# A change to a kernel

A Trainium2 kernel in raw Bass. Each change is traced through the code before it is run; then its result is given, and at the end why.

## The inputs

The reference program's inputs, by name, type and shape:

~~~text
x: float32 [2, 1024, 256]
cond_256: float32 [2, 64]
mask_SxS_bk1: bool [1024, 1024]
L0_cond_rms_w: float32 [256]
L0_cond_wg_W: float32 [256, 8]
L0_cond_wg_b: float32 [8]
L0_cond_gg_W: float32 [64, 8]
L0_cond_gg_b: float32 [8]
L0_cond_W1: float32 [8, 256, 512]
L0_cond_b1: float32 [8, 512]
L0_cond_W2: float32 [8, 512, 512]
L0_cond_b2: float32 [8, 512]
L0_cond_W3: float32 [8, 512, 256]
L0_cond_b3: float32 [8, 256]
L0_attn_Wqkv: float32 [256, 768]
L0_attn_bqkv: float32 [768]
L0_attn_Wg: float32 [256, 682]
L0_attn_bg: float32 [682]
L0_attn_Wu: float32 [256, 682]
L0_attn_bu: float32 [682]
L0_attn_Wd: float32 [682, 256]
L0_attn_bd: float32 [256]
L0_attn_g1: float32 [256]
L0_attn_b1: float32 [256]
L0_attn_g2: float32 [256]
L0_attn_b2: float32 [256]
L0_cond2_Wq: float32 [256, 256]
L0_cond2_Wk: float32 [256, 256]
L0_cond2_Wv: float32 [256, 256]
L0_cond2_Wo: float32 [256, 256]
L0_cond2_rms_scale: float32 [256]
L0_cond2_Wc: float32 [512, 64]
L0_cond2_bc: float32 [512]
L0_ffn_gate_w: float32 [16, 256]
L0_ffn_w_gate: float32 [16, 256, 128]
L0_ffn_w_up: float32 [16, 256, 128]
L0_ffn_w_down: float32 [16, 128, 256]
L0_ffn_sw_gate: float32 [256, 128]
L0_ffn_sw_up: float32 [256, 128]
L0_ffn_sw_down: float32 [128, 256]
~~~

## The kernel

This version passes the check below. Parts that the changes do not touch are left out, as marked.

~~~python
from contextlib import ExitStack
import concourse.bass as bass
from concourse import mybir
ALU = mybir.AluOpType
ACT = mybir.ActivationFunctionType
F32 = mybir.dt.float32
F32R = mybir.dt.float32r
BF16 = mybir.dt.bfloat16
I32 = mybir.dt.int32
U32 = mybir.dt.uint32
U8 = mybir.dt.uint8
AX = mybir.AxisListType
P = 128
GT = 512
ET = 256
# ... lines 16 to 19 left out
        self.eng, self.sem, self.base, self.k = eng, sem, 0, 0
# ... lines 21 to 27 left out
def adaln_block(nc, d, out):
    T, D = d["x"].shape
    B = d["cond"].shape[0]
    S = T // B
    C = d["cond"].shape[1]
    NT, KC, G = T // P, D // P, T // GT
    TG = GT // P
    NB = NT // B
    E1, _, M1 = d["W1"].shape
# ... lines 37 to 47 left out
    with ExitStack() as ctx:
        def sem(name):
            return ctx.enter_context(nc.semaphore(name))
        def sb(name, shape, dt=F32):
            return ctx.enter_context(nc.sbuf_tensor(name, shape, dt))
# ... lines 53 to 55 left out
        act_hi = sb("act_hi", [P, KC, T], F32R)
        act_lo = sb("act_lo", [P, KC, T], F32R)
        actT = (act_hi, act_lo)
        y = sb("y", [P, NT, D])
        TILES = 2 * T // ET + 2 * (E1 - 2) + 2
        LONG = (TILES + T // ET) * ET
        x_rows = nc.dram_tensor("x_rows", [LONG, D], F32, kind="Internal").ap()
        y_rows = nc.dram_tensor("y_rows", [LONG, D], F32, kind="Internal").ap()
        top2 = sb("top2", [P, NT, 8])
        place = sb("place", [P, NT, 2], U32)
        tiles = sb("tiles", [P, 3, E1], I32)
        dve_chain = Chain(None, sem("dve_chain"))
        turned, hi_done, lo_done = sem("tr_turned"), sem("tr_hi"), sem("tr_lo")
        turns_done = [0]
        gate_sems = []
        x_tok = d["x"].rearrange("(i p) d -> p i d", p=P)
        def norm_rows(chain, act_req, act_ack, n_done, var_ap, tmp, eps, scale=1.0):
            chain.link(chain.eng.tensor_scalar(tmp, var_ap, scale, eps, ALU.mult, ALU.add))
# ... lines 74 to 80 stand in the diff
            loaded, tok_in, w_in = [sem(f"g1_xT{g}") for g in range(G)], sem("g1_x"), sem("g1_w")
            idn, flat, flat_out = sem("g1_ident"), sem("g1_flat"), sem("g1_flatout")
            wready, asplit = sem("g1_wready"), sem("g1_split")
            sq, logit, cbias = sem("g1_sq"), sem("g1_logit"), sem("g1_cbias")
            filled, selected, ranked, placed, scattered = (sem(f"g1_{x}") for x in (
                "filled", "selected", "ranked", "placed", "scattered"))
            root_in, root, ein, eout = sem("g1_rootin"), sem("g1_root"), sem("g1_ein"), sem("g1_eout")
            with ExitStack() as st:
                def sbl(name, shape, dt=F32):
                    return st.enter_context(nc.sbuf_tensor(name, shape, dt))
                xT = sbl("g1_xTraw", [P, KC, T])
                xk = sbl("g1_xtok", [P, NT, D])
                junk = sbl("g1_junk", [P, D])
                lgT = sbl("g1_lgT", [E1, T])
                wg = sbl("g1_wg", [P, KC, E1])
                rw = sbl("g1_rw", [P, KC])
                wgh, wgl = sbl("g1_wgh", [P, KC, E1], F32R), sbl("g1_wgl", [P, KC, E1], F32R)
                bia, bib = sbl("g1_ba", [P, E1]), sbl("g1_bb", [P, E1])
                gg = sbl("g1_gg", [C, E1])
                cT, cTb = sbl("g1_cT", [C, B]), sbl("g1_cTb", [C, B, P])
# ... lines 101 to 110 left out
                thr, tri8 = sbl("g1_thr", [P, T // ET]), sbl("g1_tri8", [P, E1, E1])
                cmp_, nt, bt = sbl("g1_cmp", [P, E1, T // ET]), sbl("g1_nt", [P, E1]), sbl("g1_bt", [P, E1])
                pf = sbl("g1_pf", [P, NT, 2])
                ones, tri = sbl("g1_ones", [P, P], BF16), sbl("g1_tri", [P, P], BF16)
                zero = sbl("g1_zero", [P, D])
                block = st.enter_context(nc.Block())
                @block.sync
                def _(sp):
                    sp.dma_start(wg[:, :, :], d["wg_W"].rearrange("(k p) e -> p k e", p=P)).then_inc(w_in, 16)
                    sp.dma_start(rw[:, :], d["rms_w_cols"]).then_inc(w_in, 16)
                    sp.dma_start(bia[:, :], d["wg_b"].partition_broadcast(P)).then_inc(w_in, 16)
                    sp.dma_start(bib[:, :], d["gg_b"].partition_broadcast(P)).then_inc(w_in, 16)
                    sp.dma_start(gg[:, :], d["gg_W"]).then_inc(w_in, 16)
                    sp.dma_start(cT[:, :], d["condT"]).then_inc(w_in, 16)
                    for g in range(G):
                        sp.dma_start(xT[:, :, g * GT:(g + 1) * GT],
                                     d["xT"].rearrange("(k p) t -> p k t", p=P)[:, :, g * GT:(g + 1) * GT]).then_inc(loaded[g], 16)
                    sp.wait_ge(idn, 8)
                    rows = x_rows[0:TILES * ET, :].rearrange("(p n) d -> p n d", p=P)
                    part = TILES * ET // P // 4
                    for n in range(4):
# ... lines 132 to 137 stand in the diff
                    pool.wait_ge(idn, 1)
                    pool.affine_select(out=ident[:, :], in_=ident[:, :], compare_op=ALU.not_equal, fill=1.0,
                                       base=0, pattern=[[-1, P]], channel_multiplier=1).then_inc(idn, 1)
                    pool.iota(io[:, :], pattern=[[1, E1]], base=0, channel_multiplier=0,
                              allow_small_or_imprecise_dtypes=True).then_inc(idn, 1)
                    pool.iota(thr[:, :], pattern=[[ET, T // ET]], base=0, channel_multiplier=0,
                              allow_small_or_imprecise_dtypes=True).then_inc(idn, 1)
                    pool.memset(ones[:, :], 1.0).then_inc(idn, 1)
                    pool.memset(tri[:, :], 1.0).then_inc(idn, 1)
                    pool.memset(tri8[:, :, :], 1.0).then_inc(idn, 1)
                    pool.memset(zero[:, :], 0.0).then_inc(idn, 1)
                    pool.wait_ge(idn, 8)
                    pool.affine_select(out=tri[:, :], in_=tri[:, :], compare_op=ALU.is_gt, fill=0.0,
                                       base=0, pattern=[[1, P]], channel_multiplier=-1).then_inc(idn, 1)
                    pool.affine_select(out=tri8[:, :, :], in_=tri8[:, :, :], compare_op=ALU.is_gt, fill=0.0,
                                       base=0, pattern=[[1, E1], [-1, E1]], channel_multiplier=0).then_inc(idn, 1)
                    pool.wait_ge(filled, 16 * 4)
                    pool.wait_ge(placed, 1)
                    pool.wait_ge(tok_in, 16)
                    for i in range(NT):
                        for n in range(2):
                            pool.indirect_dma_start(
                                out=x_rows, out_offset=bass.IndirectOffsetOnAxis(ap=place[:, i, n:n + 1], axis=0),
                                in_=xk[:, i, :], in_offset=None).then_inc(scattered, 16)
                    pool.wait_ge(scattered, 16 * 2 * NT)
                @block.scalar
                def _(act):
                    act.dma_start(xk[:, :, :], x_tok).then_inc(tok_in, 16)
                    act.wait_ge(tok_in, 16)
                    for i in range(NT):
                        if i:
                            act.wait_ge(sq, i)
                        act.activation(junk[:, :], xk[:, i, :], ACT.Square,
                                       accum_out=ss[:, i:i + 1]).then_inc(sq, 1)
                    for g in range(G):
                        act.wait_ge(flat, g + 1)
                        act.activation(lgT[:, g * GT:(g + 1) * GT], ps[3 + g][0:E1, :], ACT.Copy).then_inc(flat_out, 1)
                    act.wait_ge(root_in, 1)
                    act.activation(r[:, :], r[:, :], ACT.Sqrt).then_inc(root, 1)
                    act.wait_ge(ein, 1)
                    act.activation(w8[:, :, :], z[:, :, :], ACT.Exp).then_inc(eout, 1)
                @block.vector
                def _(dve):
                    ch = dve_chain.on(dve)
# ... lines 182 to 186 left out
                    dve.tensor_copy(cTb[:, :, :], cT[:, :].unsqueeze(2).to_broadcast([C, B, P])).then_inc(wready, 1)
# ... lines 188 to 197 left out
                    ch.link(dve.tensor_tensor(bb[:, :, :], ps[1][:, 0:B * E1].rearrange("p (b e) -> p b e", b=B),
                                              bia[:, :].unsqueeze(1).to_broadcast([P, B, E1]), ALU.add))
                    dve.wait_ge(logit, 1)
                    ch.link(dve.tensor_tensor(z[:, :, :], ps[0][:, 0:NT * E1].rearrange("p (i e) -> p i e", i=NT),
                                              r[:, :].unsqueeze(2).to_broadcast([P, NT, E1]), ALU.mult))
                    for b in range(B):
                        ch.link(dve.tensor_tensor(z[:, b * NB:(b + 1) * NB, :], z[:, b * NB:(b + 1) * NB, :],
                                                  bb[:, b, :].unsqueeze(1).to_broadcast([P, NB, E1]), ALU.add))
                    ch.link(dve.tensor_reduce(mx[:, :], z[:, :, :], AX.X, ALU.max))
                    dve.tensor_tensor(z[:, :, :], z[:, :, :], mx[:, :].unsqueeze(2).to_broadcast([P, NT, E1]),
# ... lines 208 to 211 left out
                    ch.link(dve.tensor_tensor(w8[:, :, :], w8[:, :, :],
                                              sm[:, :].unsqueeze(2).to_broadcast([P, NT, E1]), ALU.mult))
# ... lines 214 to 222 left out
                    for n in range(2):
                        ch.link(dve.tensor_tensor(oh[n][:, :, :], io[:, :].unsqueeze(1).to_broadcast([P, NT, E1]),
# ... lines 225 to 230 left out
                    ch.link(dve.tensor_tensor(cmp_[:, :, :], cnt[:, :].unsqueeze(2).to_broadcast([P, E1, T // ET]),
                                              thr[:, :].unsqueeze(1).to_broadcast([P, E1, T // ET]), ALU.is_gt))
                    ch.link(dve.tensor_reduce(nt[:, :], cmp_[:, :, :], AX.X, ALU.add))
                    ch.link(dve.tensor_scalar(nt[:, :], nt[:, :], 2.0, None, ALU.max))
                    ch.link(dve.tensor_tensor(tri8[:, :, :], tri8[:, :, :],
                                              nt[:, :].unsqueeze(1).to_broadcast([P, E1, E1]), ALU.mult))
                    ch.link(dve.tensor_reduce(bt[:, :], tri8[:, :, :], AX.X, ALU.add))
                    ch.link(dve.tensor_copy(tiles[:, 0, :], nt[:, :]))
                    ch.link(dve.tensor_copy(tiles[:, 1, :], bt[:, :]))
                    ch.link(dve.tensor_reduce(sm[:, 0:1], nt[:, :], AX.X, ALU.add))
                    ch.link(dve.tensor_scalar(tiles[:, 2, 0:1], sm[:, 0:1], -1.0, float(LONG // ET - 1),
                                              ALU.mult, ALU.add))
                    ch.link(dve.tensor_scalar(bt[:, :], bt[:, :], float(ET), float(ET), ALU.mult, ALU.add))
                    ch.link(dve.tensor_tensor(pos[:, :, :], ps[2][:, 0:NT * E1].rearrange("p (i e) -> p i e", i=NT),
                                              bt[:, :].unsqueeze(1).to_broadcast([P, NT, E1]), ALU.add))
# ... lines 246 to 248 left out
                    dve.tensor_copy(place[:, :, :], pf[:, :, :]).then_inc(placed, 1)
# ... lines 250 to 273 left out
                        pe.matmul(ps[2][:, k * E1:NT * E1], ones[:, :],
                                  sel[:, 0:NT - k, :].rearrange("p i e -> p (i e)"), start=False, stop=k == NT - 1)
                    pe.matmul(ps[2][:, NT * E1:(NT + 1) * E1], ones[:, :], selsum[:, :],
                              start=False, stop=True, skip_group_check=True).then_inc(ranked, 1)
        O2, O3 = KC * M1, KC * M1 + MC * M1
        NW = O3 + MC * D
        PARTS = ((0, O2, KC), (O2, O3, MC), (O3, NW, MC))
        def expert1_loader(raw, rawb, rawb3, win):
            def load_weights(sp, e):
                for n, (name, (o, o_end, c)) in enumerate(zip(("W1", "W2", "W3"), PARTS)):
                    src = d[name].rearrange("e (c p) n -> p e c n", p=P)[:, bass.ds(e, 1), :, :]
                    sp.dma_start(raw[:, o:o_end].rearrange("p (a c n) -> p a c n", a=1, c=c), src).then_inc(win[n], 16)
                    if n == 0:
                        for m in range(2):
                            sp.dma_start(rawb[:, m:m + 1, :], d[f"b{m + 1}_cols"][:, bass.ds(e, 1), :]).then_inc(win[n], 16)
                    if n == 2:
# ... lines 290 to 301 stand in the diff
            assert TT * D == GT and 2 * ET == GT and KC * ET == GT
            with ExitStack() as st:
                def sbl(name, shape, dt=F32):
                    return st.enter_context(nc.sbuf_tensor(name, shape, dt))
                w = [[sbl(f"e1_w{p}{h}", [P, NW], F32R) for h in "hl"] for p in range(2)]
                h1 = [sbl(f"e1_h1{h}", [P, MC, ET], F32R) for h in "hl"]
# ... lines 308 to 314 stand in the diff
                def experts(eng, between, step):
                    def turn(t, last):
                        for par in range(2):
                            e = bass.ds(2 * t + par, 1)
                            count = eng.value_load(tiles[0:1, 0, e], min_val=2, max_val=T // ET)
                            first = eng.value_load(tiles[0:1, 1, e], min_val=0, max_val=TILES - 3)
                            step(first, par, 1 - par, (t, par, last))
                            between(t, par, last)
                            with eng.Fori(1, count) as i:
                                step(first + i, par, par, None)
                    with eng.Fori(0, E1 // 2 - 1) as t:
                        turn(t, False)
                    turn(E1 // 2 - 1, True)
                    count = eng.value_load(tiles[0:1, 0, E1 - 1:E1], min_val=2, max_val=T // ET)
                    first = eng.value_load(tiles[0:1, 1, E1 - 1:E1], min_val=0, max_val=TILES - 3)
                    return first + count
                def load_rows(eng, n):
                    eng.dma_start(tile4(xg), rows(x_rows, n)).then_inc(xin, 16)
                rows = lambda v, n: v.rearrange("(n j p) d -> p n j d", p=P, j=TT)[:, bass.ds(n, 1), :, :]
                tile4 = lambda v: v[:, :, :].unsqueeze(1)
                @block.sync
                def _(sp):
                    def store_rows(n):
                        sp.wait_ge(o_add, n + 2)
                        sp.dma_start(rows(y_rows, n), tile4(yo)).then_inc(stored, 16)
                    def step(n, par, par3, _):
                        store_rows(n)
                    def between(t, par, last):
# ... lines 343 to 345 left out
                        sp.wait_ge(wsp, 3 * (e + 2))
                        load_weights(sp, e + 2)
                    sp.wait_ge(wsp, 3)
                    load_weights(sp, 1)
# ... lines 350 to 352 left out
                def _(pe):
                    def turn_rows(n):
                        pe.wait_ge(xin, (n + 1) * 16)
                        for k in range(KC):
                            for j in range(TT):
                                last = pe.transpose(ps[5][:, k * ET + j * P:k * ET + (j + 1) * P],
                                                    xg[:, j, k * P:(k + 1) * P], ident[:, :])
                        last.then_inc(xturned, 1)
                    def hidden(wt, o, kc, src, n, half):
                        for m in range(MC):
# ... lines 363 to 365 left out
                            bank = ps[c // 2][:, (c % 2) * ET:(c % 2 + 1) * ET]
                            for k in range(kc):
                                if half and m == 0 and k % 2 == 0:
                                    pe.wait_ge(h_s, (n + 1) * CP + k // 2 + 1)
                                for i, (a, b) in enumerate(PASSES):
                                    last = pe.matmul(bank, wt[a][:, o + k * M1 + m * P:o + k * M1 + (m + 1) * P],
                                                     src[b][:, k, :], start=k + i == 0, stop=k == kc - 1 and i == 2)
                            last.then_inc(h_ps, 1)
                    def layer3(wt, n):
                        pe.wait_ge(h_s, (n + 1) * CP)
                        pe.wait_ge(o_add, n + 1)
                        for j in range(TT):
                            for i, (k, (a, b)) in enumerate((k, p) for k in range(MC) for p in PASSES):
                                last = pe.matmul(ps[4][:, j * D:(j + 1) * D], h2[a][:, k, j * P:(j + 1) * P],
                                                 wt[b][:, O3 + k * D:O3 + (k + 1) * D],
                                                 start=i == 0, stop=i == 3 * MC - 1)
# ... lines 382 to 393 stand in the diff
                    layer3(w[1], n)
                @block.scalar
                def _(act):
                    act.nop().then_inc(evac, CH)
                    def rows_hi(n):
                        act.wait_ge(xturned, n + 1)
                        act.activation(xs[0][:, :, :], ps[5][:, :].rearrange("p (k t) -> p k t", k=KC),
# ... lines 401 to 407 stand in the diff
                                rows_hi(n + 1)
                            if c % 2 == 0:
                                act.wait_ge(h_ps, n * CH + c + 2)
                                act.wait_ge(h_s, n * CP + c // 2 + 1)
                            act.activation(u[:, c // 2, c % 2, :], ps[c // 2][:, (c % 2) * ET:(c % 2 + 1) * ET],
                                           ACT.Relu, bias=bias[:, par, c // MC, c % MC:c % MC + 1]).then_inc(evac, 1)
                    load_rows(act, 1)
                    rows_hi(0)
                    experts(act, lambda *_: None, step)
                @block.gpsimd
                def _(pool):
                    for v in (h2[0][:, :, :], h2[1][:, :, :], w[1][0][:, O3:NW], w[1][1][:, O3:NW]):
# ... lines 420 to 431 stand in the diff
                            k = 2 * (c % (CP // 2))
                            pool.wait_ge(h_hi, n * CP + c + 1)
                            pool.tensor_tensor(h[1][:, k:k + 2, :], u[:, c, :, :], h[0][:, k:k + 2, :],
# ... lines 435 to 441 stand in the diff
                    ch = Chain(dve, wch)
                    dve.nop().then_inc(o_add, 1)
                    dve.nop().then_inc(stored, 16)
                    def split_weights(par, e, n):
                        o, o_end, _ = PARTS[n]
                        dve.wait_ge(win[n], (e + 1) * (48, 16, 32)[n])
                        if n == 0:
                            ch.link(dve.tensor_copy(bias[:, par, :, :], rawb[:, :, :]))
                        if n == 2:
                            ch.link(dve.tensor_copy(bias3[:, par, :], rawb3[:, :]))
                        ch.link(dve.tensor_copy(w[par][0][:, o:o_end], raw[:, o:o_end]))
                        dve.tensor_tensor(w[par][1][:, o:o_end], raw[:, o:o_end], w[par][0][:, o:o_end],
                                          ALU.subtract).then_inc(wsp, 1)
                    def rows_lo(n):
                        dve.wait_ge(xhi, n + 1)
                        dve.tensor_tensor(xs[1][:, :, :], ps[5][:, :].rearrange("p (k t) -> p k t", k=KC),
                                          xs[0][:, :, :], ALU.subtract).then_inc(xsp, 1)
# ... lines 459 to 463 left out
                    def output(n, par3):
                        dve.wait_ge(o_ps, n + 1)
                        dve.wait_ge(stored, (n + 1) * 16)
                        dve.tensor_tensor(yo[:, :, :], ps[4][:, :].rearrange("p (j d) -> p j d", j=TT),
                                          bias3[:, par3, :].unsqueeze(1).to_broadcast([P, TT, D]),
                                          ALU.add).then_inc(o_add, 1)
                    def step(n, par, par3, at):
                        def next_weights(part):
                            if at is not None and not (at[2] and at[1]):
                                if part == 0:
                                    ch.base, ch.k = before + (2 * at[0] + at[1]) * 5, 0
                                split_weights(1 - par, 2 * at[0] + at[1] + 1, part)
                        for c in range(CP // 2):
                            hi(n, c)
                        next_weights(0)
                        output(n, par3)
                        rows_lo(n + 1)
                        next_weights(1)
# ... lines 482 to 491 stand in the diff
        def weights_split(dve, ch, pairs, done):
            for raw, hi, lo in pairs:
                ch.link(dve.tensor_copy(hi, raw))
                dve.tensor_tensor(lo, raw, hi, ALU.subtract).then_inc(done, 1)
        def norm_root(chain, req, var_ap, tmp, eps, scale=1.0):
            chain.eng.tensor_scalar(tmp, var_ap, scale, eps, ALU.mult, ALU.add).then_inc(req, 1)
        def stage_linear_attention(qp, ff_raw, ff_in):
            gathered = [sem(f"la_in{g}") for g in range(G)]
            w_in, wsp, ones, gin = sem("la_win"), sem("la_wsplit"), sem("la_ones"), sem("la_gin")
            half, summed = sem("la_half"), sem("la_summed")
            qps, qact, qsum, qhi = sem("la_qps"), sem("la_qact"), sem("la_qsum"), sem("la_qhi")
            kps, kt, ke, ksum, khi = sem("la_kps"), sem("la_kt"), sem("la_ke"), sem("la_ksum"), sem("la_khi")
            qlo, klo = [sem(f"la_qlo{n}") for n in range(2)], [sem(f"la_klo{n}") for n in range(2)]
            kvps, kvdone, nps, nuse = sem("la_kvps"), sem("la_kvdone"), sem("la_nps"), sem("la_nuse")
            rreq, root, normed, densum = sem("la_rreq"), sem("la_root"), sem("la_normed"), sem("la_densum")
            n0 = turns_done[0]
            turns_done[0] += 2 * KC * G
            with ExitStack() as st:
                def sbl(name, shape, dt=F32):
                    return st.enter_context(nc.sbuf_tensor(name, shape, dt))
                two = sbl("la_two", [P, NT, 2, D])
                raw = sbl("la_raw", [P, KC, 3 * D])
# ... lines 514 to 558 left out
                def _(sp):
                    sp.dma_start(raw[:, :, :], d["Wqkv"].rearrange("(k p) n -> p k n", p=P)).then_inc(w_in, 16)
# ... lines 561 to 567 left out
                def _(pe):
# ... lines 569 to 601 left out
                    def keys_values(i):
                        low_parts(pe, klo, i, NT)
                        b, first, fin = i // NB, i % NB == 0, i % NB == NB - 1
                        if i == 0:
                            pe.wait_ge(ones, 6)
                        if b and first:
                            pe.wait_ge(kvdone, b)
                        for c in range(KC):
                            for n, (p_, q_) in enumerate(PASSES):
                                last = pe.matmul(ps[5 + c][:, 0:LW], kt_s[i % 2][p_][:, c * P:(c + 1) * P],
                                                 kt_s[i % 2][q_][:, D:D + LW], start=first and n == 0,
# ... lines 613 to 624 left out
                    pe.wait_ge(wsp, 1)
# ... lines 626 to 695 left out
                def _(pool):
# ... lines 697 to 702 left out
                    for i in range(NT):
                        for n in range(2):
                            pool.indirect_dma_start(
                                out=two[:, i, n, :], out_offset=None, in_=y_rows,
                                in_offset=bass.IndirectOffsetOnAxis(ap=place[:, i, n:n + 1], axis=0))\
# ... lines 708 to 714 left out
                def _(dve):
# ... lines 716 to 783 left out
                    weights_split(dve, ch, [(raw[:, :, :], w[0][:, :, :], w[1][:, :, :])], wsp)
# ... lines 785 to 821 left out
        def group_rows(row):
            return row.unsqueeze(1).to_broadcast([P, TG, D])
# ... lines 824 to 836 left out
        def stage_feed_forward(raw, raw_in):
            d_in, wsp, gin, bin_, padded = (sem(f"ff_{x}") for x in ("din", "wsplit", "gin", "bin", "padded"))
# ... lines 839 to 843 left out
            with ExitStack() as st:
                def sbl(name, shape, dt=F32):
                    return st.enter_context(nc.sbuf_tensor(name, shape, dt))
# ... lines 847 to 872 left out
                def _(pe):
                    def up(s):
                        g, m = s // FC, s % FC
                        for v, (wt, bank) in enumerate(((wg, ps[s % 2]), (wu, ps[2 + s % 2]))):
                            if s == 0:
                                pe.wait_ge(wsp, v + 1)
# ... lines 879 to 885 left out
                    def down(g):
                        if g == 0:
                            pe.wait_ge(wsp, 3)
# ... lines 889 to 961 left out
                def _(dve):
# ... lines 963 to 967 left out
                    for n, wt in enumerate((wg, wu)):
                        dve.wait_ge(raw_in[n], 16)
                        weights_split(dve, ch, [(raw[n][:, :, :], wt[0][:, :, 0:F], wt[1][:, :, 0:F])], wsp)
# ... lines 971 to 1006 left out
                    for s in range(NS):
# ... lines 1008 to 1010 left out
                        if s == 0:
                            dve.wait_ge(d_in, 32)
                            weights_split(dve, ch, [(rawd[:, :, :], wd[0][:, :, :], wd[1][:, :, :])], wsp)
# ... lines 1014 to 1027 left out
        def stage_project(kT, v_tok, n_live, live_at, mbias, pen, identb):
            w_in, wsp = sem("pj_win"), sem("pj_wsplit")
            qps, qhi, qlo, vps, vev = (sem(f"pj_{x}") for x in ("qps", "qhi", "qlo", "vps", "vev"))
            m_in, cnt_in, cnt_ps, mready, cset = (sem(f"pj_{x}") for x in ("min", "cntin", "cntps", "mready", "cset"))
            with ExitStack() as st:
                def sbl(name, shape, dt=F32):
                    return st.enter_context(nc.sbuf_tensor(name, shape, dt))
                raw = sbl("pj_raw", [P, 3, KC, D])
# ... lines 1036 to 1045 left out
                def _(sp):
                    for n, name in enumerate(("WqT", "WkT", "WvT")):
                        sp.dma_start(raw[:, n, :, :], d[name].rearrange("(k p) n -> p k n", p=P)).then_inc(w_in, 16)
# ... lines 1049 to 1055 left out
                def _(pe):
                    u = 0
                    for n in range(2):
                        pe.wait_ge(wsp, n + 1)
# ... lines 1060 to 1069 left out
                    pe.wait_ge(wsp, 3)
# ... lines 1071 to 1091 left out
                def _(dve):
                    ch = dve_chain.on(dve)
                    for n in range(3):
                        dve.wait_ge(w_in, 48)
                        weights_split(dve, ch, [(raw[:, n, :, :], w[0][:, n, :, :], w[1][:, n, :, :])], wsp)
# ... lines 1097 to 1127 left out
        def stage_attention(kT, v_tok, n_live, live_at, mbias, pen, identb, load_ahead):
# ... lines 1129 to 1132 left out
            with ExitStack() as st:
                def sbl(name, shape, dt=F32):
                    return st.enter_context(nc.sbuf_tensor(name, shape, dt))
                hm = sbl("at_hm", [P, HC])
                ones = sbl("at_ones", [P, HC])
                assert KC * T == B * KC * HC * P
# ... lines 1139 to 1150 left out
                NSTEP = QT * KC
# ... lines 1152 to 1156 left out
                at = lambda s: (s // NSTEP, (s % NSTEP) // KC, s % KC)
                hs = lambda c: slice(c * HC, (c + 1) * HC)
                def key_tile(eng, part, b, c, jt):
                    return eng.tensor_tensor(
                        kb[part][:, b, c, :, :],
                        kT[part][:, c, bass.ds(b * S + jt * P, P)].unsqueeze(1).to_broadcast([P, HC, P]),
                        hm[:, :].unsqueeze(2).to_broadcast([P, HC, P]), ALU.mult)
# ... lines 1164 to 1167 left out
                def _(pe):
                    n = nc.tensor.value_load(n_live[0:1, 0:1], min_val=1, max_val=QT)
                    pe.nop().then_inc(ptps, 2)
                    def scores(j, s):
                        b, u, c = at(s)
# ... lines 1173 to 1180 left out
                        for h2 in range(HC // HB):
# ... lines 1182 to 1185 left out
                            last = pe.matmul(bank[:, :], identb[:, :],
                                             mb[:, u, :].unsqueeze(1).to_broadcast([P, HB, P]),
# ... lines 1188 to 1196 left out
                    def values(j, s):
                        b, u, c = at(s)
# ... lines 1199 to 1206 left out
                    with pe.Fori(0, n) as j:
# ... lines 1208 to 1217 left out
                def _(act):
                    n = nc.scalar.value_load(n_live[0:1, 0:1], min_val=1, max_val=QT)
# ... lines 1220 to 1225 left out
                    with act.Fori(0, n) as j:
# ... lines 1227 to 1233 left out
                def _(pool):
                    n = nc.gpsimd.value_load(n_live[0:1, 0:1], min_val=1, max_val=QT)
# ... lines 1236 to 1249 left out
                    def scale(j, s):
                        b, u, c = at(s)
# ... lines 1252 to 1254 left out
                        pool.tensor_tensor(acc[:, b, u, hs(c), :], acc[:, b, u, hs(c), :],
                                           pn[:, s % 2, NP:NP + HC].unsqueeze(2).to_broadcast([P, HC, HD + 1]),
                                           ALU.mult).then_inc(scaled, 1)
                    def factor(j, s):
                        b, u, c = at(s)
# ... lines 1260 to 1268 left out
                    with pool.Fori(0, n) as j:
                        jt = nc.gpsimd.value_load(live_at[0:1, bass.ds(j, 1)], min_val=0, max_val=QT - 1)
# ... lines 1271 to 1273 left out
                        pool.tensor_copy(vb[:, :, :, 0:HD], v_tok[:, :, :].rearrange("p (b q) (h e) -> p b q h e", b=B, e=HD)
                                         [:, :, bass.ds(jt, 1), :, :].rearrange("p b q h e -> p (b q) h e")).then_inc(vb_set, 1)
# ... lines 1276 to 1284 left out
                def _(dve):
                    n = nc.vector.value_load(n_live[0:1, 0:1], min_val=1, max_val=QT)
# ... lines 1287 to 1289 left out
                    LAG = 4
                    def add(j, s):
                        b, u, c = at(s)
# ... lines 1293 to 1298 left out
                    with dve.Fori(0, n) as j:
                        jt = nc.vector.value_load(live_at[0:1, bass.ds(j, 1)], min_val=0, max_val=QT - 1)
# ... lines 1301 to 1303 left out
                        dve.tensor_copy(mb[:, :, :], mbias[:, :, bass.ds(jt * P, P)]).then_inc(mb_set, 1)
                        for s in range(NS):
                            b, u, c = at(s)
# ... lines 1307 to 1319 left out
                            dve.tensor_tensor(pn[:, s % 2, 0:NP].rearrange("p (h t) -> p h t", t=P), scr(s),
                                              mn[:, s % 2, :].unsqueeze(2).to_broadcast([P, HC, P]),
# ... lines 1322 to 1327 left out
                    for b in range(B):
                        last = dve.tensor_tensor(rc[:, b * QT:(b + 1) * QT, :], rc[:, b * QT:(b + 1) * QT, :],
                                                 pen[:, :].unsqueeze(2).to_broadcast([P, QT, NH]), ALU.add)
                    last.then_inc(fin, 1)
                    dve.wait_ge(fin, 2)
                    for i in range(B * QT):
                        dve.tensor_tensor(v_tok[:, i, :].rearrange("p (h e) -> p h e", e=HD),
                                          acc[:, i // QT, i % QT, :, 0:HD],
                                          rc[:, i, :].unsqueeze(2).to_broadcast([P, NH, HD]), ALU.mult)
        def stage_condition(xc, comb, pre, loaded, e2_raw, e2_w, e2_in, e2_split):
            raw, wc, cT, bc, rs, gw = pre
            names = ("sil", "csb", "mod", "wsp", "ops", "copied", "sq", "rreq", "root", "normed", "sq2",
                     "rturned", "rhi", "rlo", "gsq", "groot", "gnormed", "gps", "gsp", "lps", "zin", "zout", "root2", "flat", "flatout")
            (sil, csb, modp, wsp, ops, copied, sq, rreq, root, normed, sq2,
# ... lines 1342 to 1344 left out
            with ExitStack() as st:
                def sbl(name, shape, dt=F32):
                    return st.enter_context(nc.sbuf_tensor(name, shape, dt))
# ... lines 1348 to 1351 left out
                lgT = sbl("cd_lgT", [E2, T])
# ... lines 1353 to 1359 left out
                def _(pe):
# ... lines 1361 to 1398 left out
                    pe.wait_ge(wsp, 1)
# ... lines 1400 to 1456 left out
                def _(dve):
                    ch = dve_chain.on(dve)
                    bc3 = lambda v: v.unsqueeze(2).to_broadcast([P, NT, E2])
# ... lines 1460 to 1476 left out
                    dve.tensor_copy(cb[:, :, :], cT[:, :].unsqueeze(2).to_broadcast([C, B, P])).then_inc(csb, 1)
                    weights_split(dve, ch, [(raw[:, :, :], w[0][:, :, :], w[1][:, :, :])], wsp)
# ... lines 1479 to 1534 left out
        def load_expert2(sp, raw, win, e, slot):
            for name, o, c, n in (("w_gate", 0, KC, H2), ("w_up", OU, KC, H2), ("w_down", OD, 1, D)):
                src = d[name].rearrange("e (c p) n -> p e c n", p=P)[:, bass.ds(e, 1), :, :]
                sp.dma_start(raw[:, slot, o:o + c * n].rearrange("p (a c n) -> p a c n", a=1, c=c),
                             src).then_inc(win[slot], 16)
        def stage_experts2(comb, raw, w, win, wsp):
            names = ("dve", "hps", "sil", "h32", "hhi", "hsp", "ops", "used", "out")
            dch, hps, sil, h32d, hhi, hsp, ops, used, stored = (sem(f"e2_{x}") for x in names)
            LAG = 2
# ... lines 1544 to 1546 left out
            with ExitStack() as st:
                def sbl(name, shape, dt=F32):
                    return st.enter_context(nc.sbuf_tensor(name, shape, dt))
# ... lines 1550 to 1553 left out
                def _(sp):
                    with sp.Fori(1, E2 // 2) as t:
                        for slot in range(2):
                            sp.wait_ge(wsp, 2 * t - 1 + slot)
                            load_expert2(sp, raw, win, 2 * t + slot, slot)
                    sp.wait_ge(wsp, E2 - 1)
                    for name, o, c, n in (("sw_gate", 0, KC, H2), ("sw_up", OU, KC, H2), ("sw_down", OD, 1, D)):
                        sp.dma_start(raw[:, 0, o:o + c * n].rearrange("p (c n) -> p c n", c=c),
                                     d[name].rearrange("(c p) n -> p c n", p=P)).then_inc(win[0], 16)
# ... lines 1563 to 1568 left out
                def _(pe):
                    def up(s, step, e):
                        par, g = (s // G) % 2, s % G
                        if g == 0:
                            pe.wait_ge(wsp, e + 1)
# ... lines 1574 to 1591 left out
                    with pe.Fori(0, E2 // 2) as t:
# ... lines 1593 to 1599 left out
                def hidden_steps(eng, body):
                    for s in range(LAG):
                        body(s, s, None, 0, False)
                    with eng.Fori(0, E2 // 2 - 1) as t:
# ... lines 1604 to 1610 left out
                def _(act):
                    act.nop().then_inc(sil, 2)
                    def body(s, step, *_):
                        if s is None:
# ... lines 1615 to 1620 left out
                def _(pool):
                    def body(s, step, *_):
                        if s is None:
# ... lines 1624 to 1629 left out
                def _(dve):
                    dve.nop().then_inc(h32d, 2)
                    dve.nop().then_inc(used, 4)
                    def split(par, loads, ch):
                        dve.wait_ge(win[par], 48 * loads)
                        ch.link(dve.tensor_copy(w[par][0][:, :], raw[:, par, :]))
                        dve.tensor_tensor(w[par][1][:, :], raw[:, par, :], w[par][0][:, :], ALU.subtract).then_inc(wsp, 1)
                    chains = [Chain(dve, dch), Chain(dve, sem("e2_dve2"))]
                    def body(s, step, out_s, t, last_turn):
                        if s is not None:
                            dve.wait_ge(sil, step + 3)
                            dve.wait_ge(hps, 2 * step + 2)
                            if out_s is not None:
# ... lines 1643 to 1647 left out
                        if out_s is not None:
                            g = out_s % G
                            first = (step - LAG) * TG
                            for j in range(TG):
                                i = g * TG + j
                                dve.wait_ge(ops, first + j + 1)
                                dve.wait_ge(used, first + 1)
                                dve.scalar_tensor_tensor(out=y[:, i, :], in0=ps[4 + j][:, 0:D],
                                                         scalar=comb[:, i, bass.ds(2 * t + out_s // G, 1)],
                                                         in1=y[:, i, :], op0=ALU.mult, op1=ALU.add).then_inc(used, 1)
                            if g == G - 1 and s is not None:
                                par = out_s // G
                                if not (last_turn and par):
                                    chains[par].base, chains[par].k = t, 0
                                    split(par, t + 2, chains[par])
                    hidden_steps(dve, body)
        with ExitStack() as st:
            raw1 = [st.enter_context(nc.sbuf_tensor(f"e1_raw{n}", shape, F32))
# ... lines 1666 to 1673 stand in the diff
            ff_in = [sem(f"ff_in{n}") for n in range(2)]
            stage_linear_attention(qp, ff_raw, ff_in)
            stage_feed_forward(ff_raw, ff_in)
        v_tok = sb("v_tok", [P, NT, D])
        pre = (sb("cd_raw", [P, KC, D]), sb("cd_wc", [C, 2 * D]), sb("cd_cT", [C, B]), sb("cd_bc", [P, 2 * D]),
               sb("cd_rs", [P, D]), sb("cd_gw", [E2, D]))
        e2_raw = sb("e2_raw", [P, 2, NW2])
        pre_in, e2_in, e2_split = sem("cd_loaded"), [sem(f"e2_in{n}") for n in range(2)], sem("e2_split")
        def load_ahead(sp):
            raw, wc, cT, bc, rs, gw = pre
            sp.dma_start(cT[:, :], d["condT"]).then_inc(pre_in, 16)
            sp.dma_start(gw[:, :], d["gate_w"]).then_inc(pre_in, 16)
            sp.dma_start(raw[:, :, :], d["WoT"].rearrange("(k p) n -> p k n", p=P)).then_inc(pre_in, 16)
            sp.dma_start(wc[:, :], d["WcT"]).then_inc(pre_in, 16)
            sp.dma_start(bc[:, :], d["bc"].partition_broadcast(P)).then_inc(pre_in, 16)
            sp.dma_start(rs[:, :], d["rms_scale"].partition_broadcast(P)).then_inc(pre_in, 16)
            for slot in range(2):
                load_expert2(sp, e2_raw, e2_in, slot, slot)
        with ExitStack() as st:
            def sbm(name, shape, dt=F32):
                return st.enter_context(nc.sbuf_tensor(name, shape, dt))
            kT = [sbm(f"kT{h}", [P, KC, T], F32R) for h in "hl"]
# ... lines 1696 to 1704 left out
def kernel(**inputs):
# ... lines 1706 to 1711 left out
    arrays = {
        "x": x.reshape(-1, x.shape[-1]), "xT": x.reshape(-1, x.shape[-1]).T,
        "cond": a["cond_256"], "condT": a["cond_256"].T, "mask": a["mask_SxS_bk1"].view(np.int32),
# ... lines 1715 to 1719 left out
        "WqT": a["L0_cond2_Wq"].T, "WkT": a["L0_cond2_Wk"].T, "WvT": a["L0_cond2_Wv"].T,
        "WoT": a["L0_cond2_Wo"].T, "rms_scale": a["L0_cond2_rms_scale"], "WcT": a["L0_cond2_Wc"].T,
# ... lines 1722 to 1730 left out
    def cols(v):
        return v[:v.size // P * P].reshape(-1, P).T
# ... lines 1733 to 1742 left out
~~~

## The check

Each version is built for the chip and then run in the instruction-level simulator with its race detector on. The run must end, and the outputs must be finite and agree with the reference within bounds. A version can fail by a data race, a semaphore race, a deadlock, NaN or inf, wrong values, a read of memory that it has not written, or a refusal by the build. The simulator fills memory that was never written with NaN and refuses most reads of bytes that still belong to an earlier tile.

## Change 1, to the kernel above

~~~diff
--- before.py
+++ after.py
@@ -74,7 +74,7 @@
             chain.eng.tensor_copy(tmp, tmp).then_inc(act_req, 1)
             chain.eng.wait_ge(act_ack, n_done)
             chain.link(chain.eng.reciprocal(tmp, tmp))
-        def stage_gate1(load_weights):
+        def stage_gate1(load_weights, unused):
             def sem(name):
                 gate_sems.append(nc.alloc_semaphore(name=name))
                 return gate_sems[-1]
@@ -132,6 +132,13 @@
                         sp.dma_start(rows[:, n * part:(n + 1) * part, :],
                                      zero[:, :].unsqueeze(1).to_broadcast([P, part, D])).then_inc(filled, 16)
                     load_weights(sp, 0)
+                    sp.wait_ge(placed, 1)
+                    count = sp.value_load(tiles[0:1, 0, E1 - 1:E1], min_val=2, max_val=T // ET)
+                    first = sp.value_load(tiles[0:1, 1, E1 - 1:E1], min_val=0, max_val=TILES - 3)
+                    with sp.Fori(first + count + 1, LONG // ET) as n:
+                        for j in range(ET // P):
+                            sp.dma_start(y_rows.rearrange("(n j p) d -> p n j d", p=P, j=ET // P)[:, bass.ds(n, 1), j, :],
+                                         zero[:, :].unsqueeze(1)).then_inc(unused, 16)
                 @block.gpsimd
                 def _(pool):
                     pool.memset(ident[:, :], 0.0).then_inc(idn, 1)
@@ -290,12 +297,11 @@
                         sp.dma_start(rawb3[:, :], d["b3"].rearrange("e d -> (e d)")[bass.ds(e * D, D)]
                                      .partition_broadcast(P)).then_inc(win[n], 16)
             return load_weights
-        def stage_experts1(raw, rawb, rawb3, win, load_weights):
+        def stage_experts1(raw, rawb, rawb3, win, load_weights, unused):
             wsp, wch = sem("e1_wsplit"), sem("e1_dve")
             xin, xturned, xhi, xsp = sem("e1_xin"), sem("e1_xturned"), sem("e1_xhi"), sem("e1_xsplit")
             h_ps, evac, h_hi, h_s = sem("e1_hps"), sem("e1_evac"), sem("e1_hhi"), sem("e1_hsplit")
             o_ps, o_add, stored, zeroed = sem("e1_ops"), sem("e1_oadd"), sem("e1_stored"), sem("e1_zeroed")
-            unused = sem("e1_unused")
             CH = 2 * MC
             CP = CH // 2
             TT = ET // P
@@ -308,7 +314,7 @@
                 h2 = [sbl(f"e1_h2{h}", [P, MC, ET], F32R) for h in "hl"]
                 u = sbl("e1_u", [P, CP, 2, ET])
                 xg, xs = sbl("e1_xg", [P, TT, D]), [sbl(f"e1_xs{h}", [P, KC, ET], F32R) for h in "hl"]
-                yo, nobody = sbl("e1_yo", [P, TT, D]), sbl("e1_nobody", [P, TT, D])
+                yo = sbl("e1_yo", [P, TT, D])
                 bias, bias3 = sbl("e1_bias", [P, 2, 2, MC]), sbl("e1_bias3", [P, 2, D])
                 nc.clear_and_free_semaphores(gate_sems)
                 block = st.enter_context(nc.Block())
@@ -382,12 +388,16 @@
                         last.then_inc(o_ps, 1)
                     def step(n, par, par3, at):
                         if at is not None:
-                            pe.wait_ge(wsp, (2 * at[0] + at[1] + 1) * 3)
+                            pe.wait_ge(wsp, (2 * at[0] + at[1]) * 3 + 1)
                         pe.wait_ge(xsp, n + 1)
                         hidden(w[par], 0, KC, xs, n, 0)
                         layer3(w[par3], n)
                         turn_rows(n + 1)
+                        if at is not None:
+                            pe.wait_ge(wsp, (2 * at[0] + at[1]) * 3 + 2)
                         hidden(w[par], O2, MC, h1, n, 1)
+                        if at is not None:
+                            pe.wait_ge(wsp, (2 * at[0] + at[1]) * 3 + 3)
                     turn_rows(0)
                     pe.wait_ge(zeroed, 5)
                     n = experts(pe, lambda *_: None, step)
@@ -401,7 +411,7 @@
                                        ACT.Copy).then_inc(xhi, 1)
                     def step(n, par, par3, at):
                         if at is not None:
-                            act.wait_ge(wsp, (2 * at[0] + at[1] + 1) * 3)
+                            act.wait_ge(wsp, (2 * at[0] + at[1]) * 3 + 1)
                         load_rows(act, n + 2)
                         for c in range(CH):
                             if c == MC:
@@ -420,12 +430,6 @@
                         pool.memset(v.bitcast(F32), 0.0).then_inc(zeroed, 1)
                     pool.memset(bias3[:, 1, :], 0.0).then_inc(zeroed, 1)
                     pool.nop().then_inc(h_s, CP)
-                    pool.memset(nobody[:, :, :], 0.0).then_inc(zeroed, 1)
-                    pool.wait_ge(zeroed, 6)
-                    count = pool.value_load(tiles[0:1, 0, E1 - 1:E1], min_val=2, max_val=T // ET)
-                    first = pool.value_load(tiles[0:1, 1, E1 - 1:E1], min_val=0, max_val=TILES - 3)
-                    with pool.Fori(first + count + 1, LONG // ET) as n:
-                        pool.dma_start(rows(y_rows, n), tile4(nobody)).then_inc(unused, 16)
                     def step(n, par, par3, _):
                         for c in range(CP):
                             h = (h1, h2)[c // (CP // 2)]
@@ -435,7 +439,7 @@
                                                ALU.subtract).then_inc(h_s, 1)
                     n = experts(pool, lambda *_: None, step)
                     left = pool.value_load(tiles[0:1, 2, 0:1], min_val=1, max_val=LONG // ET)
-                    pool.wait_ge(unused, left * 16)
+                    pool.wait_ge(unused, left * (16 * TT))
                     pool.wait_ge(stored, n * 16 + 32)
                 @block.vector
                 def _(dve):
@@ -482,10 +486,11 @@
                         for c in range(CP // 2, CP):
                             hi(n, c)
                         next_weights(2)
-                    for n in range(3):
+                    split_weights(0, 0, 0)
+                    rows_lo(0)
+                    for n in range(1, 3):
                         split_weights(0, 0, n)
                     before = ch.k
-                    rows_lo(0)
                     dve.wait_ge(zeroed, 5)
                     n = experts(dve, lambda *_: None, step)
                     output(n, 1)
@@ -1666,8 +1671,9 @@
                     for n, shape in (("", [P, NW]), ("b", [P, 2, MC]), ("b3", [P, D]))]
             win1 = [sem(f"e1_win{n}") for n in range(3)]
             load_weights = expert1_loader(*raw1, win1)
-            stage_gate1(load_weights)
-            stage_experts1(*raw1, win1, load_weights)
+            unused = sem("y_unused")
+            stage_gate1(load_weights, unused)
+            stage_experts1(*raw1, win1, load_weights, unused)
         qp = [sb(f"qp{h}", [P, KC, T], F32R) for h in "hl"]
         with ExitStack() as st:
             ff_raw = [st.enter_context(nc.sbuf_tensor(f"ff_raw{n}", [P, KC, F], F32)) for n in range(2)]
~~~

### Trace

1. Hunks in order.
 - `stage_gate1` gains the parameter `unused`.
 - SP's gate1 program gains `wait_ge(placed, 1)`, two loads from `tiles`, and a loop of DMAs from `zero` to `y_rows` that increment `unused`.
 - `stage_experts1` takes `unused` and no longer creates it.
 - The `nobody` tile goes.
 - PE's single wait on `wsp` becomes three.
 - ACT's wait on `wsp` becomes weaker.
 - Pool loses the memset of `nobody`, the `zeroed` wait for 6, the loads and the store loop. Its wait on `unused` becomes `left * (16 * TT)`.
 - DVE does `rows_lo(0)` after part 0 of the first weights.
 - The caller makes `y_unused` in the outer stack.

2. Are the new SP reads of `tiles` ordered? DVE writes `tiles[:, 0, :]` and `tiles[:, 1, :]` through `ch.link(...)`, and later issues `dve.tensor_copy(place...).then_inc(placed, 1)`. The body of `Chain` is left out, but its use for dependent same-engine operations shows that a link is completed before the next operation. `placed >= 1` therefore covers both rows. SP runs `value_load` with the same bounds in `experts` already.

3. Do the loop bounds and counts agree? Let N be the sum of `nt`. For the last expert `first + count` is N. The loop runs n from N+1 to LONG/ET-1, which is LONG/ET-1-N trips. `tiles[:, 2, 0:1]` holds -N + LONG/ET-1, the same number. Each trip has ET // P = 2 DMAs of 16, and Pool waits for left*16*TT with TT = 2. The counts match. The declared minimum of `left` is 1, so at least two DMAs always go out.

4. Shapes: `y_rows.rearrange(...)[:, bass.ds(n, 1), j, :]` is [P, 1, D], and `zero[:, :].unsqueeze(1)` is [P, 1, D]. `zero` is filled by Pool's memset, and SP passed `sp.wait_ge(idn, 8)` before its first use. The destination rows begin at tile N+1, whereas expert stores end at tile N (PE's final `layer3(w[1], n)` and DVE's `output(n, 1)` use n = N). The `y_rows` writes are disjoint.

5. The semaphore `unused` comes from the outer `sem`, not the gate1 one that appends to `gate_sems`, so `nc.clear_and_free_semaphores(gate_sems)` does not touch it. SP's `placed` wait is over inside the gate1 block before that clear.

6. PE's staged waits. For expert e = 2t+par, DVE's increments are 3e+1, 3e+2 and 3e+3 for parts 0, 1 and 2. At e = 0 PE waits for 1, then reads `w[0]` from offset 0 up to O2. It waits for 2 before `hidden(w[par], O2, ...)`, and for 3 at the end of the step. The first `layer3(w[par3])` reads w[1] from O3, covered by `pe.wait_ge(zeroed, 5)`. The next step's `layer3(w[par])` reads part 2 of this expert after the wait for 3. At e = 7, say, the values are 22, 23, 24, and DVE makes them during expert 6's step. The waits suffice for each part read.

7. ACT's wait. ACT reads `bias[:, par, ...]`, written by `ch.link(dve.tensor_copy(bias[:, par, :, :], rawb...))` in part 0 before that part's `wsp` increment. The value 3e+1 covers it.

8. Does DVE's reordering deadlock? `rows_lo(0)` waits `xhi >= 1`, from ACT's `rows_hi(0)`, which needs `xturned >= 1` from `turn_rows(0)`, which needs only the row load. None needs weights. The links before `before = ch.k` are still 2+1+2 = 5, matching the `* 5` in `next_weights`. SP's `wait_ge(wsp, 3)` is met after the three parts. No cycle.

9. Pool's removal: `zeroed` now reaches 4 + 1 = 5, and the printed waits are for 5. The wait for 6 left with its block. Nothing printed needs the sixth increment.

10. How long must `zero` live? It is `sbl("g1_zero", [P, D])` in gate1's `ExitStack`, the last tile of that list. Previously its only readers were the `filled` DMAs, waited for by `pool.wait_ge(filled, 16 * 4)`. The new DMAs read it too, and their only completion signal is `unused`. In gate1 nobody waits on `unused`. SP issues them and falls off the end of the block. The one wait is Pool's, at the end of the experts stage.

11. Could the end of the gate1 block order them? The Trainium skill's DMA page says that the ordering an author has is the completion semaphore, and that nothing orders DMAs across the 16 engines. SP reaching the block's end shows only the issue of its DMAs. The kernel also lets `load_weights(sp, 0)` cross the block's end with its waits in the next stage, so DMAs do outlive it.

12. Are the bytes of `zero` reused? TT*D = 512 gives D = 256 and KC = 2. `ps[3 + g]` with eight banks bounds G at 5, so T is at most 2560. Before `zero`, the large tiles `xT`, `xk`, `lgT` take 8T + 8T + 4T = 20T bytes, at most about 50 KiB, plus small ones, some of them unseen. Experts1 starts at the same level with `w`, four tiles of NW*4 bytes. With MC = 4 (CH = 8 over `ps[0..3]`, if M1 is 512), NW is 4096, so `w` alone is 64 KiB, followed by `h1`, `h2`, `u`, `xg`, `xs`, `yo`, near 97 KiB. `zero` falls within that, wherever precisely.

13. Who writes there? Pool's `pool.memset(v.bitcast(F32), 0.0)` over `h2` and w[1] runs with no wait at the stage's start. DVE's `split_weights` fills `w` after `win`, and ACT/DVE/Pool and DMA traffic fills the rest. Does any of them wait on `unused`? None does; the removed design read `nobody`, a tile that lived through the final wait, whereas `zero` does not. As for values, late DMAs would copy what was written there into the unused rows, but those rows are not gathered by `place` as far as printed lines show.

14. Weighing. Counts, waits, shapes and `y_rows` ranges hold. The finding is the lifetime of `zero`: DMA reads issued in gate1, completed only under `unused`, against writes by experts1 to the same SBUF bytes with nothing between. This should be reported as a data race. The doubt is the exact offset and whether the block's end drains DMAs.

Verdict before the run: it fails with a data race (chance of passing: 17 in 100).

### Result

The version failed with a data race.

~~~text
RaceCondition: Single-core race (core 0)
WRITE(e1_w1h) without proper synchronization with prior op READ(g1_zero) that updates y_unused to 480, but this WRITE only waited on y_unused >= 0. The prior op is SDMA packets on HWDGE queue of SP (qSPDynamicHW) engines 0,1,2,3,4,5,6,7,8,9,10,11,12,13,14,15 (#49 on engine 0).
Prior Instruction I-110 :  SP DMACopy out=[dt.float32@y_rows_set:R[SP_tmp_108][[256, 128], [1, 256]], R64[SP_bcreg1_lo:SP_bcreg1_hi]] in=[dt.float32@g1_zero_set:[[256, 128], [1, 256]], R64[SP_bcreg1_lo:SP_bcreg1_hi]] queue=qSPDynamicHW mode=Copy oob_is_err=True cce_op=AluOpType.bypass single_packet=False ant_dge_precooked=True  update:S[y_unused]+=16
Current Instruction I-2618 :  PL Memset out=[dt.float32@e1_w1h_set+3072:[[4096, 128], [1, 1024]]] mode=Const constant=0  update:S[e1_zeroed]++1
~~~

## Trying a fix

Steps 10 to 14 found it: SP's DMA reading `g1_zero` raises `y_unused` to 480, while Pool's `e1_w1h` memset (`PL`) waited for none of it. `zero` needs a lifetime through Pool's final wait; waiting inside gate1 would give up the overlap.

~~~diff
--- before.py
+++ after.py
@@ -75,5 +75,5 @@
             chain.eng.wait_ge(act_ack, n_done)
             chain.link(chain.eng.reciprocal(tmp, tmp))
-        def stage_gate1(load_weights, unused):
+        def stage_gate1(load_weights, zero, unused):
             def sem(name):
                 gate_sems.append(nc.alloc_semaphore(name=name))
@@ -113,5 +113,4 @@
                 pf = sbl("g1_pf", [P, NT, 2])
                 ones, tri = sbl("g1_ones", [P, P], BF16), sbl("g1_tri", [P, P], BF16)
-                zero = sbl("g1_zero", [P, D])
                 block = st.enter_context(nc.Block())
                 @block.sync
@@ -1673,5 +1672,6 @@
             load_weights = expert1_loader(*raw1, win1)
             unused = sem("y_unused")
-            stage_gate1(load_weights, unused)
+            zero_row = st.enter_context(nc.sbuf_tensor("g1_zero", [P, D], F32))
+            stage_gate1(load_weights, zero_row, unused)
             stage_experts1(*raw1, win1, load_weights, unused)
         qp = [sb(f"qp{h}", [P, KC, T], F32R) for h in "hl"]
~~~

The tile now belongs to the caller's stack, so no experts tile shares its bytes, and Pool's wait for `left * (16 * TT)` precedes its release. Gate1's total is unchanged; experts1 gains D floats per partition but lost the TT*D floats of `nobody`. Counts and `y_rows` ranges stay as traced. The remaining risk is a second race hidden by the early stop, chiefly in the staged `wsp` waits, which recount cleanly. Chance of passing: 85 in 100.

The patched version passed the check.

The run confirms that a longer life for `zero` removes the reported race and that no second fault shows in the check; the patched version was not run on a chip. The patch cures the fault and adds no wait. It keeps the early stores and their overlap with experts1, and gives up D floats per partition there, fewer than the TT*D that `nobody` held. The staged `wsp` waits passed along with the rest and were not tested alone. No other printed place needs the same mend.

## Why change 1 failed

The rule comes from the Trainium skill's DMA page: the completion semaphore is the ordering that an author has. An engine may therefore overwrite a DMA's source bytes after a wait on that semaphore, its own or one that is ordered before the write, and here Pool's memset had no such wait. Before the change the stores read `nobody`, an experts1 tile that lived past Pool's final wait on `unused`.

On a chip a late DMA could copy into the unused rows what this memset has written. This memset itself writes 0, as `zero` holds, and the printed gathers read only rows named by `place`, whose computation is partly left out, so damage to an output is unclear and not run.

The trace in hindsight. The forecast before the change's run was right. Steps 10 to 13 decided it: the lifetime of `zero`, the absent wait on `unused`, and Pool's unguarded memset. Step 12 placed `zero` without an offset and assumed MC = 4; the message bears out D = 256, MC = 4 and NW = 4096, and shows the overlap. Step 2 rested on `Chain`, whose body is left out, and step 13's remark on values on partly unseen `place` lines. The result settles step 14's doubt: the end of the block did not order these DMAs for the checker. The patched version passed with the bounds, counts and staged waits of steps 3 to 8 unchanged.

To carry over. When an added DMA reads a scoped SBUF tile, check that its completion semaphore is waited for before any engine writes a later tile on the same bytes. A wait in a later stage, after the new writers, comes too late, unless the tile is moved to a scope that outlives that wait.
